# A change to a kernel

A Trainium2 kernel in Tile. Each change is traced through the code before it is run; then its result is given, and at the end why.

## The inputs

The reference program's inputs, by name, type and shape:

~~~text
x: float32 [2, 256, 256]
ctx_1024: float32 [2, 4096, 256]
mask_BxS2_bk0: bool [2, 4096]
mask_BxS2_ik0: int32 [2, 4096]
L0_xattn_Wq: float32 [256, 256]
L0_xattn_bq: float32 [256]
L0_xattn_Wk: float32 [256, 256]
L0_xattn_bk: float32 [256]
L0_xattn_Wv: float32 [256, 256]
L0_xattn_bv: float32 [256]
L0_xattn_Wo: float32 [256, 256]
L0_xattn_bo: float32 [256]
L0_attn_scale1: float32 [256]
L0_attn_scale2: float32 [256]
L0_attn_gamma: float32 [256]
L0_attn_qkv_w: float32 [768, 256]
L0_attn_proj_w: float32 [256, 256]
L0_attn_proj_b: float32 [256]
L0_attn_conv1_w: float32 [512, 256]
L0_attn_conv1_b: float32 [512]
L0_attn_conv2_w: float32 [256, 512]
L0_attn_conv2_b: float32 [256]
L0_ffn_w1_w: float32 [1024, 256]
L0_ffn_w1_s: float32 [1024]
L0_ffn_w2_w: float32 [1024, 256]
L0_ffn_w2_s: float32 [1024]
L0_ffn_h1_w: float32 [1024, 1024]
L0_ffn_h1_s: float32 [1024]
L0_ffn_h2_w: float32 [1024, 1024]
L0_ffn_h2_s: float32 [1024]
L0_ffn_w3_w: float32 [256, 1024]
L0_ffn_w3_s: float32 [256]
L1_xattn_Wq: float32 [256, 256]
L1_xattn_bq: float32 [256]
L1_xattn_Wk: float32 [256, 256]
L1_xattn_bk: float32 [256]
L1_xattn_Wv: float32 [256, 256]
L1_xattn_bv: float32 [256]
L1_attn_Wq: float32 [256, 256]
L1_attn_Wk: float32 [256, 256]
L1_attn_Wv: float32 [256, 256]
L1_attn_gamma: float32 [1]
L1_ffn_gate_w: float32 [8, 256]
L1_ffn_w_gate: float32 [8, 128, 256]
L1_ffn_w_up: float32 [8, 128, 256]
L1_ffn_w_down: float32 [8, 256, 128]
L2_xattn_Wq: float32 [256, 256]
L2_xattn_bq: float32 [256]
L2_xattn_Wk: float32 [256, 256]
L2_xattn_bk: float32 [256]
L2_xattn_Wv: float32 [256, 256]
L2_xattn_bv: float32 [256]
L2_attn_W_k: float32 [256, 256]
L2_attn_W_v: float32 [256, 256]
L2_attn_W_o: float32 [256, 256]
L2_ffn_router_w: float32 [256, 8]
L2_ffn_router_b: float32 [8]
L2_ffn_routed_w1: float32 [8, 256, 128]
L2_ffn_routed_w3: float32 [8, 256, 128]
L2_ffn_routed_w2: float32 [8, 128, 256]
L2_ffn_shared_w1: float32 [2, 256, 128]
L2_ffn_shared_w3: float32 [2, 256, 128]
L2_ffn_shared_w2: float32 [2, 128, 256]
L3_xattn_q_w: float32 [256, 256]
L3_xattn_q_b: float32 [256]
L3_xattn_k_w: float32 [256, 256]
L3_xattn_k_b: float32 [256]
L3_xattn_v_w: float32 [256, 256]
L3_xattn_v_b: float32 [256]
L3_attn_Wq: float32 [256, 256]
L3_attn_Wk: float32 [256, 256]
L3_attn_Wv: float32 [512, 256]
L3_attn_Wg: float32 [512, 256]
L3_attn_Wo: float32 [256, 512]
L3_attn_gnorm_w: float32 [128]
L3_ffn_wq: float32 [256, 256]
L3_ffn_bq: float32 [256]
L3_ffn_wk: float32 [256, 256]
L3_ffn_bk: float32 [256]
L3_ffn_wv: float32 [256, 256]
L3_ffn_bv: float32 [256]
L3_ffn_wo: float32 [256, 256]
L3_ffn_bo: float32 [256]
L3_ffn_ln1_g: float32 [256]
L3_ffn_ln1_b: float32 [256]
L3_ffn_ln2_g: float32 [256]
L3_ffn_ln2_b: float32 [256]
L3_ffn_wr: float32 [256, 8]
L3_ffn_w1: float32 [8, 256, 1024]
L3_ffn_b1: float32 [8, 1024]
L3_ffn_w2: float32 [8, 1024, 256]
L3_ffn_b2: float32 [8, 256]
~~~

## The kernel

This version passes the check below. Parts that the changes do not touch are left out, as marked.

~~~python
from contextlib import ExitStack, contextmanager
import numpy as np
import concourse.bacc as bacc
import concourse.bass as bass
import concourse.tile as tile
from concourse import mybir
from concourse.bass_utils import run_bass_kernel_spmd
F32 = mybir.dt.float32
F32R = mybir.dt.float32r
U8 = mybir.dt.uint8
I32 = mybir.dt.int32
AF = mybir.ActivationFunctionType
ALU = mybir.AluOpType
AX = mybir.AxisListType
PSUM = bass.MemoryType.PSUM
DRAM = bass.MemoryType.DRAM
P = 128
B, S, D, L = 2, 256, 256, 4096
NTOK = B * S
NT = NTOK // P
HEADS, HD = 16, 16
STRIP = 32
GRP = 4
SLOT = 1024
BIG = 1.0e30
def rows128(m):
    r, n = m.shape
    return m.reshape(r // P, P, n).transpose(1, 0, 2)
def half_swapped(w):
    return np.roll(w.reshape(4, 2, 32, -1), 1, axis=1).reshape(w.shape)
def experts(w):
    return w.transpose(1, 0, 2).reshape(w.shape[1], -1)
def _slots():
    s = []
    def slot(*parts):
        s.append(parts)
    def two(name, n, layout):
        for i in range(2):
            slot((f"{name}.{i}", 2, n, lambda a, i=i: layout(a)[:, :, i * n : (i + 1) * n]))
    def deep(name, layout):
        for i in range(2):
            slot((f"{name}.{i}", 4, 256, lambda a, i=i: layout(a)[:, 4 * i : 4 * i + 4]))
# ... lines 43 to 59 left out
    for h in ("h1", "h2"):
        for i in range(8):
            slot((f"f0.{h}.{i}", 8, 128, lambda a, h=h, i=i: rows128(a[f"L0_ffn_{h}_w"].T)[:, :, i * P : (i + 1) * P]))
    deep("f0.w3", lambda a: rows128(a["L0_ffn_w3_w"].T))
    for x, key in (("x1", "L1_xattn"), ("x2", "L2_xattn")):
        slot(
# ... lines 66 to 87 left out
    two("f2.w1", 512, lambda a: rows128(experts(a["L2_ffn_routed_w1"])))
    two("f2.w3", 512, lambda a: rows128(experts(a["L2_ffn_routed_w3"])))
    deep("f2.w2", lambda a: a["L2_ffn_routed_w2"].transpose(1, 0, 2))
    slot(
# ... lines 92 to 115 left out
SLOTS = _slots()
COLS = [
# ... lines 118 to 144 left out
ROWS = [
# ... lines 146 to 148 left out
    ("a0.gamma", 256, "L0_attn_gamma"),
    ("f0.w3", 256, "L0_ffn_w3_s"),
    ("x1.bv", 256, "L1_xattn_bv"),
    ("x2.bv", 256, "L2_xattn_bv"),
# ... lines 153 to 162 left out
def _consts():
    p = np.arange(P)
    eye = np.eye(P, dtype=np.float32)
    tri = (p[:, None] <= p[None, :]).astype(np.float32)
    diag = (p[:, None] // HD == p[None, :] // HD).astype(np.float32)
    slot = np.broadcast_to(p.astype(np.float32), (P, P))
# ... lines 169 to 179 left out
    return [
        ("eye", eye),
        ("first", first),
        ("tri", tri),
# ... lines 184 to 190 left out
def _places(sizes):
    at, places = 0, {}
    for name, n in sizes:
        places[name] = (at, n)
        at += n
    return places, at
COL_AT, NCOL = _places([(n, k) for n, k, _ in COLS])
ROW_AT, NROW = _places([(n, k) for n, k, _ in ROWS])
CONST_AT, NCONST = _places([(n, c.shape[1]) for n, c in _consts()])
def host_arrays(a):
    w = np.zeros((len(SLOTS), P, SLOT), np.float32)
    for i, parts in enumerate(SLOTS):
        at = 0
        for _, r, n, layout in parts:
# ... lines 205 to 207 left out
    for name, k, layout in COLS:
        v = layout(a)
        cols[:, COL_AT[name][0] : COL_AT[name][0] + k] = v.reshape(k, P).T if v.ndim == 1 else v.reshape(P, k)
    ctx = a["ctx_1024"].reshape(B * L, D)
    return {
# ... lines 213 to 219 left out
        "rows": np.concatenate([a[key].reshape(-1) for _, _, key in ROWS])[None, :],
        "consts": np.ascontiguousarray(np.concatenate([c for _, c in _consts()], axis=1)),
    }
class Pair:
    def __init__(self, h, l, both=None):
        self.h, self.l, self.both = h, l, both
    def __getitem__(self, at):
        return Pair(self.h[at], self.l[at])
    def rearrange(self, *a, **k):
        return Pair(self.h.rearrange(*a, **k), self.l.rearrange(*a, **k))
    @property
    def shape(self):
        return self.h.shape
class Lane:
    def __init__(self, top, name, side):
        self.top, self.name, self.side = top, name, side
        self.tc, self.nc, self.ins = top.tc, top.nc, top.ins
        self.sm = top.ctx.enter_context(self.tc.tile_pool(name=f"{name}sm", bufs=2))
        self.n, self.flip = 0, 0
        self.mm_tags, self.mm_turn = ["mm"], 0
        self.score_tags, self.score_turn = [(self, "mm")], 0
    def t(self, pool, shape, tag, dt=F32, **k):
        self.n += 1
        return pool.tile(shape, dt, tag=tag, name=f"{self.name}{tag}_{self.n}", **k)
    def t2(self, pool, shape, tag, **k):
        both = self.t(pool, [shape[0], 2] + list(shape[1:]), tag, F32R, **k)
        return Pair(both[:, 0], both[:, 1], both)
    @contextmanager
    def pool(self, name, **k):
        with self.tc.tile_pool(name=f"{self.name}{name}", side=self.side, **k) as pool:
            yield pool
    def mm(self):
        self.mm_turn = (self.mm_turn + 1) % len(self.mm_tags)
        return self.t(self.ps, [P, 512], self.mm_tags[self.mm_turn])
    def mm2(self):
        return self.mm().rearrange("p (a n) -> p a n", a=2)
    @staticmethod
    def slot(name):
        return next((i, s) for i, s in enumerate(SLOTS) if s[0][0] == name)
    def weights(self, *names, lo=None):
        wraw, wp = self.wraw, self.wp
        i, parts = self.slot(names[0])
        assert tuple(x[0] for x in parts) == names
        used = sum(r * n for _, r, n, _ in parts)
        raw = self.t(wraw, [P, SLOT], "wr")[:, :used]
        self.nc.sync.dma_start(raw, self.ins["w"][i, :, :used])
        w = self.t2(wp, [P, SLOT], "w")[:, :used]
        self.split(w, raw, lo=lo or self.top.w_lo())
        got, at = [], 0
        for _, r, n, _ in parts:
            got.append([w[:, at + k * n : at + (k + 1) * n] for k in range(r)])
            at += r * n
        return got
    def weights_plain(self, name, pool):
        i, ((_, r, n, _),) = self.slot(name)
        raw = self.t(pool, [P, SLOT], "wplain", bufs=6)
        self.nc.sync.dma_start(raw, self.ins["w"][i])
        return raw.rearrange("p (a n) -> p a n", a=r)
    def col(self, name, i=0, n=1):
        at = COL_AT[name][0] + i
        return self.top.cols[:, at : at + n]
    def row(self, name, pool, tag=None):
        at, n = ROW_AT[name]
        r = self.t(pool, [P, n], tag or f"row_{name}", bufs=1)
        self.nc.sync.dma_start(r, self.ins["rows"][0:1, at : at + n].to_broadcast([P, n]))
        return r
    def const(self, pool, name):
        at, n = CONST_AT[name]
        c = self.t(pool, [P, n], f"c_{name}", bufs=1)
        self.nc.sync.dma_start(c, self.ins["consts"][:, at : at + n])
        return c
    def copy(self, out, in_):
        self.flip ^= 1
        if self.flip:
            self.nc.vector.tensor_copy(out, in_)
        else:
            self.nc.scalar.copy(out, in_)
    def split(self, dst, src, bias=None, scale=None, lo=None):
        nc = self.nc
        if scale is not None:
            nc.scalar.activation(dst.h, src, AF.Copy, scale=scale)
            nc.vector.scalar_tensor_tensor(dst.l, src, scale, dst.h, ALU.mult, ALU.subtract)
        elif bias is not None:
            nc.scalar.activation(dst.h, src, AF.Identity, bias=bias)
            nc.vector.scalar_tensor_tensor(dst.l, src, bias, dst.h, ALU.add, ALU.subtract)
        else:
            nc.scalar.copy(dst.h, src)
            if lo is nc.gpsimd:
                lo.tensor_tensor(dst.l, src, dst.h.bitcast(F32), ALU.subtract)
            else:
                nc.vector.tensor_sub(dst.l, src, dst.h)
    def mm3(self, out, a, b, start, stop):
        for i, (x, y) in enumerate(((a.h, b.h), (a.h, b.l), (a.l, b.h))):
            self.nc.tensor.matmul(out, lhsT=x, rhs=y, start=start and i == 0, stop=stop and i == 2)
    def power(self, out, in_):
        self.nc.gpsimd.tensor_tensor(out, in_, self.top.mhalf[:, : in_.shape[1]], ALU.pow)
    def layernorm(self, x, pool, tag="xn", bufs=1, second=None):
        nc = self.nc
        st = self.t(self.sm, [P, 2, 6], "bn_st")
        mv = self.t(self.sm, [P, 2, 2], "bn_mv")
        for i in range(2):
            nc.vector.bn_stats(st[:, i, :], x[:, i, :])
            nc.vector.bn_aggr(mv[:, i, :], st[:, i, :])
        n = 2 if second is None else 4
        ve = self.t(self.sm, [P, n], f"bn_ve{n}")
        if second is not None:
            nc.vector.tensor_scalar(ve[:, 2:], mv[:, :, 1], second[1], second[2], ALU.mult, ALU.add)
        nc.vector.tensor_scalar(ve[:, :2], mv[:, :, 1], 1e-5, None, ALU.add)
        rs = self.t(self.sm, [P, n], f"bn_rs{n}")
        self.power(rs, ve)
        xn = [self.t(pool, [P, 2, D], tag, bufs=bufs)]
        if second is not None:
            xn.insert(0, self.t(pool, [P, 2, D], second[0], bufs=bufs))
        for j, y in enumerate(xn):
            r = rs[:, n - 2 - 2 * j :]
            for i in range(2):
                nc.vector.tensor_scalar(y[:, i, :], x[:, i, :], mv[:, i, 0:1], r[:, i : i + 1], ALU.subtract, ALU.mult)
        return xn[0] if second is None else xn[::-1]
    def transpose2(self, x, c):
        ps = self.mm2()
        for a in range(2):
            for i in range(2):
                self.nc.tensor.transpose(ps[:, a, i * P : (i + 1) * P], x[:, i, (c + a) * P : (c + a + 1) * P], self.top.eye)
        return ps
    def transposed(self, x, pool, tag, n=2, scale=None, bias=None, plain=None, bufs=1):
        nc = self.nc
        xT = self.t2(pool, [P, n, S], tag, bufs=bufs)
        for c in range(0, n, 2):
            ps = self.transpose2(x, c)
            if scale is not None:
                u = self.t(pool, [P, 2, S], tag + "s", bufs=1)
                for a in range(2):
                    if bias is None:
                        nc.vector.tensor_scalar(u[:, a, :], ps[:, a, :], self.col(scale, c + a), None, ALU.mult)
                    else:
                        nc.vector.tensor_scalar(u[:, a, :], ps[:, a, :], self.col(scale, c + a), self.col(bias, c + a), ALU.mult, ALU.add)
                ps = u
            if plain is not None:
                nc.scalar.copy(plain[:, c : c + 2, :], ps)
            self.split(xT[:, c : c + 2, :], ps)
        return xT
    def proj_t(self, w, xT, m, n=2):
        ps = self.mm2()
        for a in range(n):
            for c, wc in enumerate(w):
                self.mm3(ps[:, a, :], wc[:, (m + a) * P : (m + a + 1) * P], xT[:, c, :], c == 0, c == len(w) - 1)
        return ps
    def proj(self, w, xT):
        ps = self.mm2()
        for t in range(2):
            for c, wc in enumerate(w):
                self.mm3(ps[:, t, :], xT[:, c, t * P : (t + 1) * P], wc, c == 0, c == len(w) - 1)
        return ps
    def proj_t_split(self, w, xT, pool, tag, bias=None, scale=None, **k):
        out = self.t2(pool, [P, 2, S], tag, **k)
        ps = self.proj_t(w, xT, 0)
        if bias is None:
            self.split(out, ps, scale=scale)
        else:
            for m in range(2):
                self.split(out[:, m, :], ps[:, m, :], self.col(bias, m))
        return out
    @staticmethod
    def pair(r):
        return r.unsqueeze(1).to_broadcast([P, 2, r.shape[1]])
    def add_rows(self, x, row, pool, tag="xb"):
        xb = self.t(pool, [P, 2, D], tag, bufs=1)
        self.nc.gpsimd.tensor_tensor(xb, x, self.pair(row), ALU.add)
        return xb
    def dram(self, shape, name):
        return self.t(self.top.dram, shape, name)
    ADD = 3 * HD
    def to_dram(self, pair, dst):
        self.nc.sync.dma_start(dst.rearrange("r m p n -> p r m n"), pair.both.bitcast(F32))
    def rows_from(self, x, at, n, src, step=1):
        to = x[at : at + step * (n - 1) + 1 : step].bitcast(F32)
        self.nc.sync.dma_start(to, src.bitcast(F32) if src.dtype == F32R else src)
    def stack(self, x, src, heads, parts, at=0, step=1):
        for i, r in enumerate(parts):
            part = src[r].rearrange("m (h d) n -> d (m h) n", d=HD)
            self.rows_from(x, at + i * HD * step, HD, part[:, heads, :], step)
    KEYS, QUERIES = (0, 0, 1), (0, 1, 0)
    def stack_tile(self, pool, tag, n, ones=(), heads=GRP):
        x = self.t(pool, [P, heads, n], tag, F32R, bufs=1)
        self.nc.gpsimd.memset(x.bitcast(F32), 0.0)
        for at, k in ones:
            for j in range(0, heads, GRP):
                self.rows_from(x[:, j : j + GRP, :].rearrange("p j n -> p (j n)"), at, k, self.top.fill_d[:k, : GRP * n])
        return x
    def shift_rows(self, mp, nm, qs, step=1):
        nc, n = self.nc, nm.shape[2]
        both = self.t(self.sm, [P, 2, 2, n], f"sh_both{n}", F32R)
        nc.vector.tensor_copy(both[:, :, 0, :], nm)
        nc.vector.tensor_sub(both[:, :, 1, :], nm, both[:, :, 0, :].bitcast(F32))
        both = both.bitcast(F32)
        def rest(tie=lambda inst: None):
            ps = self.mm()
            for t in range(2):
                tie(nc.tensor.transpose(ps[: 2 * n, t * P : (t + 1) * P], both[:, t, :, :].rearrange("p a j -> p (a j)"), self.top.eye))
            sh = self.t(mp, [2 * n, S], "sh_row", F32R, bufs=1)
            nc.vector.tensor_copy(sh, ps[: 2 * n, :S])
            for q, at in qs:
                self.rows_from(q, at, 2, sh, step)
        return rest
    def mh_scores(self, mp, keys, queries, scale, tie=lambda inst: None, between=lambda: None):
        nc = self.nc
        p = self.t(mp, [P, GRP, S], "p", bufs=self.p_bufs)
        for a in range(0, GRP, 2):
            ps = self.score()
            for j in range(2):
                tie(nc.tensor.matmul(ps[:, j, :], lhsT=keys(a + j), rhs=queries(a + j), start=True, stop=True))
            self.last_exp = nc.scalar.activation(p[:, a : a + 2, :], ps, AF.Exp, scale=scale)
            between()
        return p
    def mh_values(self, p, v, acc, start, stop, after=None, tie=lambda inst: None):
        for j in range(GRP):
            inst = self.nc.tensor.matmul(acc[STRIP * j : STRIP * j + v(j).shape[1], :S], lhsT=v(j), rhs=p[:, j, :], start=start, stop=stop)
            tie(inst)
            if after is not None:
                order = mybir.DependencyInfo(mybir.DependencyClass.Sync, mybir.DependencyReason.DATA)
                self.tc.add_manual_dep(inst.ins, after.ins.name, order, reason="together")
    def score(self):
        self.score_turn = (self.score_turn + 1) % len(self.score_tags)
        lane, tag = self.score_tags[self.score_turn]
        return lane.t(lane.ps, [P, 512], tag).rearrange("p (a n) -> p a n", a=2)
    def mh_finish(self, g, acc, o, full=True):
        nc = self.nc
        self.ot_turn ^= 1
        oT = self.ots[self.ot_turn]
        if full:
            nc.vector.tensor_copy(oT, acc[:, :S])
        else:
            for j in range(GRP):
                nc.vector.tensor_copy(oT[STRIP * j : STRIP * j + HD + 1, :], acc[STRIP * j : STRIP * j + HD + 1, :S])
        def rest(tie=lambda inst: None):
            ps = self.mm()
            for t in range(2):
                tie(nc.tensor.transpose(ps[:, t * P : (t + 1) * P], oT[:, t * P : (t + 1) * P], self.top.eye))
            ps4 = ps[:, :S].rearrange("p (t j r) -> p t j r", t=2, j=4)
            ri = self.t(self.sm, [P, 2, 4], "mh_ri")
            nc.vector.reciprocal(ri, ps4[:, :, :, HD])
            nc.vector.tensor_mul(
                o[:, :, g * 64 : (g + 1) * 64].rearrange("p t (j d) -> p t j d", j=4),
                ps4[:, :, :, :HD],
                ri.unsqueeze(3).to_broadcast([P, 2, 4, HD]),
            )
        return rest
    def mh_tiles(self, mp):
        self.ots = [self.t(mp, [P, S], f"ot{i}", bufs=1) for i in range(2)]
        self.ot_turn = 0
        for x in self.ots:
            self.nc.gpsimd.memset(x, 0.0)
class Perceiver:
    def __init__(self, ctx, tc, ins, out):
        self.ctx, self.tc, self.nc, self.ins, self.out = ctx, tc, tc.nc, ins, out
        pool = lambda name, **k: ctx.enter_context(tc.tile_pool(name=name, **k))
        self.fix = pool("fix", bufs=1)
        self.xs = pool("x", bufs=2)
        self.dram = pool("dram", bufs=1, space=DRAM)
        self.a, self.x = Lane(self, "a", "left"), Lane(self, "x", "right")
        self.w_turn = 0
    def w_lo(self):
        self.w_turn += 1
        return self.nc.gpsimd if self.w_turn % 2 else None
    def new_x(self, b):
        return self.a.t(self.xs, [P, 2, D], f"x{b}")
    UN = 512
    CK = 256
    JOIN = 4
    def x_queries(self, xp, n, x):
        k, nc = self.a, self.nc
        pre, scale = f"x{n}", (1.0 / 16.0, 1.0, 4.0)[n]
        wq, wk = k.weights(f"{pre}.wq", f"{pre}.wk")
        qkT = self.x.t2(xp, [P, 2, S], "qkT", bufs=2)
        qb, fill = (self.x.t(self.x.sm, [P, 2], tag) for tag in ("qb", "fill"))
        with k.pool("xq", bufs=1) as ap:
            xnT = k.transposed(k.layernorm(x, ap), ap, "xnT")
            qf = k.t(ap, [P, 2, S], "qf")
            ps = k.proj_t(wq, xnT, 0)
            for m in range(2):
                nc.scalar.activation(qf[:, m, :], ps[:, m, :], AF.Identity, bias=k.col(f"{pre}.bq", m))
            qT = k.t2(ap, [P, 2, S], "qT")
            k.split(qT, qf)
            k.split(qkT, k.proj_t(wk, qT, 0), scale=scale)
            psb = k.mm()
            for i in range(2):
                for c in range(2):
                    nc.tensor.matmul(psb[:, i : i + 1], lhsT=qf[:, c, i * P : (i + 1) * P], rhs=k.col(f"{pre}.bk", c), start=c == 0, stop=c == 1)
            nc.vector.tensor_scalar(qb, psb[:, :2], scale, None, ALU.mult)
            if n == 0:
                nc.vector.tensor_scalar(fill, qb, -1.0, -1.0e9, ALU.mult, ALU.add)
        return qkT, qb, fill
    def xattn_mean(self, xp, n, b, queries):
        k, nc = self.x, self.nc
        masked = n == 0
        n_u, n_h = L // self.UN, self.UN // self.CK
        qkT, qb, fill = queries
        ctxT = self.ins["ctxT"].rearrange("(c p) n -> p c n", p=P)
        joined = [None, None]
        prep = self.PREP.get((n, b), ())
        if prep:
            w3 = k.weights("x3.wk", "x3.wv")
        for u in range(n_u):
            v = u % self.JOIN
            if v == 0:
                nm = [k.t(k.sm, [P, self.JOIN], f"nm{q}") for q in range(2)]
                su = [k.t(k.sm, [P, self.JOIN], f"su{q}") for q in range(2)]
                ou = [k.t(xp, [P, self.JOIN, D], f"ou{q}", bufs=1) for q in range(2)]
            if masked:
                gone = k.t(xp, [P, self.UN], "gone", U8, bufs=2)
                at = u * self.UN
                nc.sync.dma_start(gone, self.ins["keep"][b : b + 1, at : at + self.UN].to_broadcast([P, self.UN]))
                nc.vector.tensor_scalar(gone, gone, 0.0, None, ALU.is_equal)
            kx, vx = [], []
            for h in range(n_h):
                at = b * L + u * self.UN + h * self.CK
                for got, name in ((kx, "kx"), (vx, "vx")):
                    both = k.t(xp, [P, 2, 2, self.CK], name, F32R, bufs=self.KV_BUFS[name])
                    got.append(Pair(both[:, 0], both[:, 1]))
                    raw = k.t(xp, [P, 2, self.CK], "raw", bufs=self.KV_BUFS["raw"])
                    if name == "kx":
                        nc.sync.dma_start(raw, ctxT[:, :, at : at + self.CK])
                    else:
                        nc.sync.dma_start(raw, self.ins["ctx"][at : at + self.CK, :].rearrange("(k p) d -> p k d", p=P))
                    k.split(got[h], raw, lo=nc.gpsimd if self.POOL[name] else None)
            for q in range(2):
                ps = k.t(k.ps, [P, self.UN], "s")
                for h in range(n_h):
                    for c in range(2):
                        k.mm3(ps[:, h * self.CK : (h + 1) * self.CK], qkT[:, c, q * P : (q + 1) * P], kx[h][:, c, :], c == 0, c == 1)
                if masked:
                    nc.vector.copy_predicated(ps, gone, fill[:, q : q + 1].to_broadcast([P, self.UN]))
                nc.vector.tensor_reduce(nm[q][:, v : v + 1], ps, axis=AX.X, op=ALU.max, negate=True)
                p = k.t(xp, [P, self.UN], "p", bufs=2)
                nc.scalar.activation(p, ps, AF.Exp, bias=nm[q][:, v : v + 1], accum_out=su[q][:, v : v + 1])
                pst = k.mm()
                for t in range(self.UN // P):
                    nc.tensor.transpose(pst[:, t * P : (t + 1) * P], p[:, t * P : (t + 1) * P], self.eye)
                pT = k.t2(xp, [P, self.UN], "pT", bufs=2)
                k.split(pT, pst)
                acc = k.mm()[:, :D]
                for t in range(self.UN // P):
                    k.mm3(acc, pT[:, t * P : (t + 1) * P], vx[t // 2][:, t % 2, :], t == 0, t == self.UN // P - 1)
                nc.scalar.copy(ou[q][:, v, :], acc)
            if u in prep:
                self.prep(xp, b, u, kx, *w3)
            if v == self.JOIN - 1:
                for q in range(2):
                    joined[q] = self.join(xp, q, nm[q], su[q], ou[q], qb, joined[q])
        ps = k.mm2()
        for q in range(2):
            _, total, o = joined[q]
            r = k.t(k.sm, [P, 1], "ur")
            nc.vector.reciprocal(r, total)
            nc.vector.tensor_scalar(o, o, r, None, ALU.mult)
            for c in range(2):
                nc.tensor.transpose(ps[:, c, q * P : (q + 1) * P], o[:, c * P : (c + 1) * P], self.eye)
        oT = k.t2(xp, [P, 2, S], "qA", bufs=1)
        k.split(oT, ps)
        return oT
    def join(self, xp, q, nm, su, ou, qb, more):
        k, nc = self.x, self.nc
        n = self.JOIN
        e = k.t(k.sm, [P, n + 1], f"ue{q}")
        nc.vector.tensor_scalar(e[:, :n], nm, -1.0, qb[:, q : q + 1], ALU.mult, ALU.add)
        if more is not None:
            nc.vector.tensor_scalar(e[:, n : n + 1], more[0], -1.0, None, ALU.mult)
            n += 1
        m = k.t(k.sm, [P, 1], f"um{q}")
        nc.vector.tensor_reduce(m, e[:, :n], axis=AX.X, op=ALU.max, negate=True)
        nc.scalar.activation(e[:, :n], e[:, :n], AF.Exp, bias=m)
        se = k.t(k.sm, [P, n], f"us{q}{n}")
        nc.vector.tensor_mul(se[:, : self.JOIN], su, e[:, : self.JOIN])
        if more is not None:
            nc.vector.tensor_mul(se[:, n - 1 : n], more[1], e[:, n - 1 : n])
        total = k.t(k.sm, [P, 1], f"ut{q}")
        nc.vector.reduce_sum(total, se, axis=AX.X)
        if more is None:
            o = k.t(xp, [P, D], f"o{q}", bufs=1)
            nc.vector.tensor_scalar(o, ou[:, 0, :], e[:, 0:1], None, ALU.mult)
        else:
            o = more[2]
            nc.vector.tensor_scalar(o, o, e[:, n - 1 : n], None, ALU.mult)
            nc.vector.scalar_tensor_tensor(o, ou[:, 0, :], e[:, 0:1], o, ALU.mult, ALU.add)
        for u in range(1, self.JOIN):
            nc.vector.scalar_tensor_tensor(o, ou[:, u, :], e[:, u : u + 1], o, ALU.mult, ALU.add)
        return m, total, o
    def xattn(self, xp, n, b, x, queries):
        k, nc = self.x, self.nc
        pre = f"x{n}"
        oT = self.xattn_mean(xp, n, b, queries)
        y = self.new_x(b)
        if n == 0:
            wv, wo = k.weights("x0.wv", "x0.wo")
            xb = k.add_rows(x, k.row("x0.bo", xp, "bias"), xp, "xn")
            oT = k.proj_t_split(wv, oT, xp, "pT", bias="x0.bv", bufs=2)
            w = wo
        else:
            (w,) = k.weights(f"{pre}.wv")
            xb = k.add_rows(x, k.row(f"{pre}.bv", xp, "bias"), xp, "xn")
        nc.vector.tensor_add(y, k.proj(w, oT), xb)
        return y
    def prep_alone(self, xp, *stage):
        k, nc = self.x, self.nc
        b, units = self.ALONE.get(stage, (0, ()))
        if not units:
            return
        w3 = k.weights("x3.wk", "x3.wv")
        ctxT = self.ins["ctxT"].rearrange("(c p) n -> p c n", p=P)
        for u in units:
            kx = []
            for h in range(self.UN // self.CK):
                at = b * L + u * self.UN + h * self.CK
                both = k.t(xp, [P, 2, 2, self.CK], "kx", F32R, bufs=self.KV_BUFS["kx"])
                kx.append(Pair(both[:, 0], both[:, 1]))
                raw = k.t(xp, [P, 2, self.CK], "raw", bufs=self.KV_BUFS["raw"])
                nc.sync.dma_start(raw, ctxT[:, :, at : at + self.CK])
                k.split(kx[h], raw, lo=nc.gpsimd)
            self.prep(xp, b, u, kx, *w3)
    def prep(self, xp, b, u, kx, wk, wv):
        k, nc = self.x, self.nc
        for m in range(2):
            ps = k.mm()
            for h, x in enumerate(kx):
                for d in range(2):
                    k.mm3(ps[:, h * self.CK : (h + 1) * self.CK], wk[d][:, m * P : (m + 1) * P], x[:, d, :], d == 0, d == 1)
            kk = k.t2(xp, [P, self.UN], "kvk", bufs=1)
            k.split(kk, ps, k.col("x3.bk", m))
            for dst, part in ((self.kh_d, kk.h), (self.kl_d, kk.l)):
                nc.sync.dma_start(dst[b, u, :HD, 8 * m : 8 * m + 8, :].rearrange("d h n -> h d n"), part.bitcast(F32))
        v = k.t(xp, [P, 4, self.UN // P, GRP, HD + 1], "kvv", bufs=1)
        nc.gpsimd.memset(v[:, :, :, :, HD], 1.0)
        for h, x in enumerate(kx):
            ps = k.mm2()
            for t in range(2):
                for d in range(2):
                    k.mm3(ps[:, t, :], x[:, d, t * P : (t + 1) * P], wv[d], d == 0, d == 1)
            for t in range(2):
                k.copy(v[:, :, 2 * h + t, :, :HD], ps[:, t, :].rearrange("p (g j d) -> p g j d", g=4, j=GRP))
        nc.sync.dma_start(self.v_d[b, :, :, u, :].rearrange("g p n -> p g n"), v.rearrange("p g k j r -> p g (k j r)"))
    RMS = 256.0**0.5 + 1e-6
    def rmsnorm_t(self, x, ap, scale):
        k, nc = self.a, self.nc
        ss = k.t(k.sm, [P, 2], "ss")
        xr = k.t(ap, [P, 2, D], "xr")
        for i in range(2):
            nc.scalar.activation(xr[:, i, :], x[:, i, :], AF.Square, accum_out=ss[:, i : i + 1])
        rn = k.t(k.sm, [P, 2], "rn")
        k.power(rn, ss)
        for i in range(2):
            nc.vector.tensor_scalar(xr[:, i, :], x[:, i, :], rn[:, i : i + 1], self.RMS, ALU.mult, ALU.mult)
        return k.transposed(xr, ap, "xrT", scale=scale)
    def l0_attn(self, b, x):
# ... lines 673 to 677 left out
        with k.pool("a0", bufs=1) as ap:
# ... lines 679 to 687 left out
            nc.scalar.activation(sq, k.proj_t(wq, xrT, 0), AF.Square)
            nc.scalar.activation(qT, sq, AF.Exp, scale=-0.5)
            kx = k.t(ap, [P, 2, D], "kx")
            vx = k.t(ap, [P, 2, 2, 2, P], "vx")
            nc.gpsimd.memset(vx[:, :, :, 1, :], 1.0)
            for i in range(2):
                ps = k.mm()
                for c in range(2):
                    k.mm3(ps, xrT[:, c, i * P : (i + 1) * P], wkv[c], c == 0, c == 1)
                sq = k.t(ap, [P, 2, S], "sq", bufs=2)
                nc.scalar.activation(sq[:, 0, :], ps[:, :256], AF.Square)
                nc.scalar.activation(kx[:, i, :], sq[:, 0, :], AF.Exp, scale=-0.5)
                nc.vector.tensor_copy(vx[:, i, :, 0, :], ps[:, 256:].rearrange("p (c n) -> p c n", c=2))
            kv = k.t(ap, [P, 2, 256], "kv")
            ps = k.mm2()
            for c in range(2):
                for t in range(2):
                    nc.tensor.matmul(ps[:, c, :], lhsT=kx[:, t, c * P : (c + 1) * P], rhs=vx[:, t, c, :, :].rearrange("p a n -> p (a n)"), start=t == 0, stop=t == 1)
            nc.vector.tensor_mul(
                kv.rearrange("p c (a n) -> p (c a) n", a=2),
                ps.rearrange("p c (a n) -> p (c a) n", a=2),
                diag.unsqueeze(1).to_broadcast([P, 4, P]),
            )
            o = k.t(ap, [P, 2, D], "sq", bufs=2)
            for i in range(2):
                ps = k.mm()
                for c in range(2):
                    nc.tensor.matmul(ps[:, c * 256 : (c + 1) * 256], lhsT=qT[:, c, i * P : (i + 1) * P], rhs=kv[:, c, :], start=True, stop=True)
                ps5 = ps.rearrange("p (c a h d) -> p c a h d", c=2, a=2, h=8)
                den = k.t(k.sm, [P, 2, 8], "den")
# ... lines 718 to 720 left out
                nc.vector.tensor_mul(
                    o[:, i, :].rearrange("p (c h d) -> p c h d", c=2, h=8),
                    ps5[:, :, 0, :, :],
                    z.unsqueeze(3).to_broadcast([P, 2, 8, HD]),
                )
            oT = k.transposed(o, ap, "oT")
# ... lines 727 to 730 left out
            yrT = self.rmsnorm_t(y, ap, "a0.s2")
            hT = k.t2(ap, [P, 4, S], "hT")
            hf = k.t(ap, [P, 4, S], "vx")
            for m in range(0, 4, 2):
                ps = k.proj_t(conv1, yrT, m)
                for a in range(2):
                    nc.scalar.activation(hf[:, m + a, :], ps[:, a, :], AF.Gelu, bias=k.col("a0.b1", m + a))
            for m in range(0, 4, 2):
                k.split(hT[:, m : m + 2, :], hf[:, m : m + 2, :])
            base = k.t(ap, [P, 2, D], "kx")
            nc.gpsimd.tensor_tensor(base, x, y, ALU.add)
            nc.gpsimd.tensor_tensor(base, base, k.pair(b2), ALU.add)
# ... lines 743 to 747 left out
    def l0_ffn(self, b, x):
# ... lines 749 to 753 left out
        with k.pool("f0", bufs=2) as fp:
            xnT = k.transposed(k.layernorm(x, fp), fp, "xnT")
            h = k.t2(fp, [P, 8, S], "h")
            for m in range(0, 8, 2):
                psg = k.proj_t(w1[m // 4], xnT, m % 4)
# ... lines 759 to 762 left out
                for a in range(2):
                    nc.vector.scalar_tensor_tensor(u[:, a, :], psu[:, a, :], self.w12[:, m + a : m + a + 1], g[:, a, :], ALU.mult, ALU.mult)
                k.split(h[:, m : m + 2, :], u)
            for name in ("h1", "h2"):
                h2 = k.t2(fp, [P, 8, S], "h")
                for f in range(0, 8, 2):
                    ps = k.mm2()
                    u = k.t(fp, [P, 2, S], "u")
                    for a in range(2):
                        (w,) = k.weights(f"f0.{name}.{f + a}")
                        for c, wc in enumerate(w):
                            k.mm3(ps[:, a, :], wc, h[:, c, :], c == 0, c == 7)
                        nc.scalar.activation(u[:, a, :], ps[:, a, :], AF.Gelu, scale=k.col(f"f0.{name}", f + a))
                    k.split(h2[:, f : f + 2, :], u)
                h = h2
            w3 = k.weights("f0.w3.0")[0] + k.weights("f0.w3.1")[0]
            s3 = k.row("f0.w3", fp)
            out = self.new_x(b)
            u = k.t(fp, [P, 2, D], "u")
            nc.vector.tensor_mul(u, k.proj(w3, h), k.pair(s3))
            nc.gpsimd.tensor_tensor(out, u, x, ALU.add)
        return out
    def tanh_half(self, g, ps, m=None):
        nc = self.nc
        if m is None:
            nc.scalar.activation(g, ps, AF.Tanh, scale=0.5)
        else:
            for a in range(2):
                nc.scalar.activation(g[:, a, :], ps[:, a, :], AF.Tanh, scale=self.w1h[:, m + a : m + a + 1])
        nc.vector.scalar_tensor_tensor(g, g, 1.0, ps, ALU.add, ALU.mult)
    def l1_attn(self, b, x):
# ... lines 794 to 796 left out
        with k.pool("a1", bufs=1) as ap:
# ... lines 798 to 801 left out
            gT = k.proj_t_split(wk, xnT, ap, "gT")
            h = k.t2(ap, [P, 2, D], "h")
            k.split(h, k.proj(wv, xnT))
            base = k.t(ap, [P, 2, D], "base")
            nc.gpsimd.tensor_tensor(base, x, xn, ALU.add)
            out = self.new_x(b)
            ps = k.proj([fT[:, c, :] for c in range(2)], gT)
            nm = k.t(k.sm, [P, 2], "nm2")
            nc.vector.tensor_reduce(nm, ps, axis=AX.X, op=ALU.max, negate=True)
            p = k.t(ap, [P, 2, S], "p")
            su = k.t(k.sm, [P, 2], "su2")
            for t in range(2):
                nc.scalar.activation(p[:, t, :], ps[:, t, :], AF.Exp, bias=nm[:, t : t + 1], accum_out=su[:, t : t + 1])
            ri = k.t(k.sm, [P, 2], "ri2")
            nc.vector.reciprocal(ri, su)
            pT = k.transposed(p, ap, "pT")
            pso = k.proj([h[:, s, :] for s in range(2)], pT)
            u = k.t(ap, [P, 2, D], "u")
            for t in range(2):
                nc.vector.tensor_scalar(u[:, t, :], pso[:, t, :], ri[:, t : t + 1], gamma, ALU.mult, ALU.mult)
            nc.gpsimd.tensor_tensor(out, u, base, ALU.add)
        return out
    def logits(self, k, xnT, gate, bias=None, out=None):
        w = k.col(gate, 0, 16).rearrange("p (c e) -> p c e", c=2)
        ps = k.mm()[:, :16].rearrange("p (t e) -> p t e", t=2)
        for i in range(2):
            for c in range(2):
                self.nc.tensor.matmul(ps[:, i, :], lhsT=xnT[:, c, i * P : (i + 1) * P], rhs=w[:, c, :], start=c == 0, stop=c == 1)
        lg = k.t(k.sm, [P, 2, 8], "lg") if out is None else out
        if bias is None:
            self.nc.vector.tensor_copy(lg, ps)
        else:
            self.nc.vector.tensor_add(lg, ps, bias.unsqueeze(1).to_broadcast([P, 2, 8]))
        return lg
    @staticmethod
    def wide(v):
        return v.unsqueeze(2).to_broadcast([P, v.shape[1], 8])
    def first_max(self, v, tag, hot=None):
        k, nc, nt = self.a, self.nc, v.shape[1]
        mx = k.t(k.sm, [P, nt], f"fm{nt}_{tag}")
        nc.vector.reduce_max(mx, v, axis=AX.X)
        at = k.t(k.sm, [P, nt, 8], f"fm{nt}_at")
        nc.vector.tensor_tensor(at, v, self.wide(mx), ALU.is_equal)
        nc.vector.tensor_mul(at, at, self.first.unsqueeze(1).to_broadcast([P, nt, 8]))
        most = k.t(k.sm, [P, nt], f"fm{nt}_most")
        nc.vector.reduce_max(most, at, axis=AX.X)
        if hot is None:
            hot = k.t(k.sm, [P, nt, 8], f"fm{nt}_hot_{tag}")
        nc.vector.tensor_tensor(hot, at, self.wide(most), ALU.is_equal)
        return mx, hot
    def without(self, v, hot):
        k, nt = self.a, v.shape[1]
        out = k.t(k.sm, [P, nt, 8], f"without{nt}")
        self.nc.vector.scalar_tensor_tensor(out, hot, -BIG, v, ALU.mult, ALU.add)
        return out
    def along(self, fp, g):
        k, nc = self.a, self.nc
        ps = k.mm()
        for i in range(2):
            nc.tensor.transpose(ps[0:8, i * P : (i + 1) * P], g[:, i, :], self.eye)
        row = k.t(fp, [8, S], "grow", bufs=1)
        nc.vector.tensor_scalar(row, ps[0:8, :S], 0.5, None, ALU.mult)
# ... lines 864 to 866 left out
        for e in range(0, 8, 4):
            at = slice(e * S, (e + 4) * S)
            nc.sync.dma_start(out[:, e : e + 4, :].rearrange("p e n -> p (e n)"), d[:, at].to_broadcast([P, 4 * S]))
        return out
    def glu(self, fp, h, wg, wu, xT, m, gate=None):
# ... lines 872 to 877 left out
        if gate is None:
            nc.vector.scalar_tensor_tensor(u, psu, 0.5, g, ALU.mult, ALU.mult)
        else:
            nc.gpsimd.tensor_tensor(g, g, gate, ALU.mult)
            nc.vector.tensor_mul(u, psu, g)
        k.split(h, u)
    def experts_weights(self, g, u, d):
        k = self.a
        wg, wu = [None, None], [None, None]
        for i in range(2):
            (wg[i],) = k.weights(f"{g}.{i}")
            (wu[i],) = k.weights(f"{u}.{i}")
        return wg, wu, lambda: k.weights(f"{d}.0")[0] + k.weights(f"{d}.1")[0]
    def l1_ffn(self, b, x):
        k, nc = self.a, self.nc
        wg, wu, wd = self.experts_weights("f1.wg", "f1.wu", "f1.wd")
        with k.pool("f1", bufs=2) as fp:
            xn = k.layernorm(x, fp)
            xf = k.t(fp, [P, 2, S], "xf", bufs=1)
            k.copy(xf, k.transpose2(xn, 0))
            top, hot = self.first_max(self.logits(k, xf, "f1.gate"), "a")
            gates = self.along(fp, hot)
# ... lines 900 to 977 left out
        w1, w3, w2 = self.experts_weights("f2.w1", "f2.w3", "f2.w2")
# ... lines 979 to 1006 left out
    N_C = L // 1024
    RING = 7
    Q_SETS = 3
    LEAD = 1
    WIDE = 12
    STEPS = 17
    LATER = 8
    EARLY = 3
# ... lines 1015 to 1046 left out
    def x3_queries(self, b, x):
        k = self.a
        (wq,) = k.weights("x3.wq")
        with k.pool("x3q", bufs=1) as ap:
            xnT = k.transposed(k.layernorm(x, ap), ap, "xnT")
            k.to_dram(k.proj_t_split(wq, xnT, ap, "qT", bias="x3.bq"), self.q_d[b])
# ... lines 1053 to 1056 left out
        state, out, full, later = {}, {}, [], []
        tie, step, steps = lambda inst: None, 1, iter(())
        def place(at):
            i, c = divmod(at, n_c)
            b, g = divmod(i, GRP)
            return b, g, c, i
        def max_steps(at, k=k):
# ... lines 1064 to 1106 left out
        def finished(rest, b, g):
            rest(tie)
            at = slice(64 * g, 64 * g + 64)
            o = out[b][:, :, at]
            nc.gpsimd.tensor_tensor(o, o, xs[b][:, :, at], ALU.add)
            nc.gpsimd.tensor_tensor(o, o, k.pair(bv[:, at]), ALU.add)
            if g == GRP - 1:
                full.append((b, out[b]))
        def advance(n=1):
            for _ in range(n):
                next(steps, None)
                for x in later[:]:
                    x[0] -= 1
                    if not x[0]:
                        later.remove(x)
                        x[1]()
        ahead = n_c + self.LEAD
        for at in range(self.EARLY):
# ... lines 1125 to 1127 left out
        xp = self.late
        bv = k.row("x3.bv", xp)
        k.mh_tiles(xp)
        for at in range(self.EARLY, n_c):
# ... lines 1132 to 1135 left out
        for at in range(n_c, ahead):
            steps = max_steps(at)
            advance(self.STEPS)
        last = None
        self.tied = None
        for at in range(n):
# ... lines 1142 to 1164 left out
    def tie(self, inst):
        if self.tied is not None:
            order = mybir.DependencyInfo(mybir.DependencyClass.NoSync, mybir.DependencyReason.DATA)
            self.tc.add_manual_dep(inst.ins, self.tied.ins.name, order, reason="in turn")
        self.tied = inst
    @staticmethod
    def a3_weights(k):
        w = k.weights("a3.wq", "a3.wqs") + k.weights("a3.wk", "a3.wks")
        return w + k.weights("a3.wv") + k.weights("a3.wg")
# ... lines 1174 to 1237 left out
    def f3_tiles(self, k, ap):
        nc = self.nc
        v = k.t(ap, [P, 2, HEADS, STRIP], "v")
        nc.gpsimd.memset(v, 0.0)
        nc.gpsimd.memset(v[:, :, :, HD], 1.0)
        qs, ks = (k.t(ap, [P, HEADS, S], tag, F32R) for tag in "qk")
        for x, at, src in ((ks, k.ADD, 2), (qs, k.ADD, 4)):
            to = x[at:].rearrange("p j n -> p (j n)").rearrange("p (a n) -> p a n", a=2).bitcast(F32)
            nc.sync.dma_start(to, self.fill_d[src : src + P - at].unsqueeze(1).to_broadcast([P - at, 2, GRP * 512]))
        k.mh_tiles(ap)
        return qs, ks, v
# ... lines 1249 to 1297 left out
        sm = lambda tag, *n: k.t(pool, [P, NT, *n], tag)
        m = sm("r_m", 2, 8)
        mx, _ = self.first_max(lg, "a", m[:, :, 0, :])
# ... lines 1301 to 1308 left out
        nm = sm("r_nm", 2, 8)
# ... lines 1310 to 1317 left out
        su = sm("r_su")
        nc.vector.reduce_sum(su, pr, axis=AX.X)
# ... lines 1320 to 1324 left out
        nc.vector.reduce_sum(w, pk, axis=AX.X)
        den = sm("r_den")
        nc.vector.reduce_sum(den, w, axis=AX.X)
# ... lines 1328 to 1337 left out
        tri, ones, slot = consts
# ... lines 1339 to 1342 left out
        ps = [[k.mm() for _ in range(2)] for _ in range(2)]
# ... lines 1344 to 1362 left out
        acc = [k.t(k.ps, [P, 512], "acc").rearrange("p (t d) -> p t d", t=2) for _ in range(2)]
# ... lines 1364 to 1398 left out
    PREP = {(2, 1): range(2, 8)}
    ALONE = {(0, 1): (0, range(8)), (2, 1): (1, range(0, 2))}
    KV_BUFS = {"kx": 3, "vx": 3, "raw": 4}
    POOL = {"kx": 1, "vx": 1}
    @contextmanager
    def psum(self, lane, **tags):
        with self.tc.tile_pool(name=f"{lane.name}ps{lane.n}", bufs=1, space=PSUM, side=lane.side) as pool:
            lane.ps = PoolTags(pool, tags)
            yield
    def run(self):
        nc, a, x = self.nc, self.a, self.x
        self.eye = a.const(self.fix, "eye")
# ... lines 1411 to 1428 left out
        def af(n, b):
            for stage in blocks[n]:
                xb[b] = stage(b, xb[b])
            if n == 2:
                self.x3_queries(b, xb[b])
            else:
                xq[b] = self.x_queries(xp, n + 1, xb[b])
# ... lines 1436 to 1483 left out
        with self.psum(a, mm=6, acc=2), a.pool("wraw", bufs=4) as a.wraw, a.pool("w", bufs=7) as a.wp, a.pool("f3m", bufs=1) as pool:
            self.moe(h2, lg, a.t(pool, [P, NT, D], "out"), base, consts, pool)
class PoolTags:
    def __init__(self, pool, bufs):
        self.pool, self.bufs = pool, bufs
    def tile(self, shape, dt, tag, name):
        return self.pool.tile(shape, dt, tag=tag, name=name, bufs=self.bufs[tag])
def kernel(**inputs):
    arrays = host_arrays({k: np.asarray(v) for k, v in inputs.items()})
    nc = bacc.Bacc("TRN2", target_bir_lowering=False, num_devices=1)
    ins = {n: nc.dram_tensor(f"in_{n}", a.shape, mybir.dt.from_np(a.dtype), kind="ExternalInput").ap() for n, a in arrays.items()}
    out = nc.dram_tensor("out", (NTOK, D), F32, kind="ExternalOutput").ap()
    with tile.TileContext(nc, schedule_with_timeline_sim=True) as tc, ExitStack() as ctx:
        Perceiver(ctx, tc, ins, out).run()
    r = run_bass_kernel_spmd(nc, [{f"in_{n}": a for n, a in arrays.items()}], core_ids=[0])
    return r.results[0]["out"].reshape(B, S, D)
~~~

## The check

Each version is built for the chip and then run in the instruction-level simulator with its race detector on. The run must end, and the outputs must be finite and agree with the reference within bounds. A version can fail by a data race, a semaphore race, a deadlock, NaN or inf, wrong values, a read of memory that it has not written, or a refusal by the build. The simulator fills memory that was never written with NaN and refuses most reads of bytes that still belong to an earlier tile. Tile gives a tile its slot at its first write; tiles of one tag take their slots in the order in which the code first writes them, while other ready work may be reordered; a deadlock over slots is found when the kernel is built.

## Change 1, to the kernel above

~~~diff
--- before.py
+++ after.py
@@ -308,9 +308,9 @@
                 lo.tensor_tensor(dst.l, src, dst.h.bitcast(F32), ALU.subtract)
             else:
                 nc.vector.tensor_sub(dst.l, src, dst.h)
-    def mm3(self, out, a, b, start, stop):
+    def mm3(self, out, a, b, start, stop, tie=lambda inst: None):
         for i, (x, y) in enumerate(((a.h, b.h), (a.h, b.l), (a.l, b.h))):
-            self.nc.tensor.matmul(out, lhsT=x, rhs=y, start=start and i == 0, stop=stop and i == 2)
+            tie(self.nc.tensor.matmul(out, lhsT=x, rhs=y, start=start and i == 0, stop=stop and i == 2))
     def power(self, out, in_):
         self.nc.gpsimd.tensor_tensor(out, in_, self.top.mhalf[:, : in_.shape[1]], ALU.pow)
     def layernorm(self, x, pool, tag="xn", bufs=1, second=None):
@@ -469,6 +469,15 @@
         self.ot_turn = 0
         for x in self.ots:
             self.nc.gpsimd.memset(x, 0.0)
+class Turns:
+    def __init__(self, tc):
+        self.tc, self.last = tc, {}
+    def put(self, inst):
+        engine = inst.ins.engine
+        if engine in self.last:
+            order = mybir.DependencyInfo(mybir.DependencyClass.NoSync, mybir.DependencyReason.DATA)
+            self.tc.add_manual_dep(inst.ins, self.last[engine].ins.name, order, reason="in turn")
+        self.last[engine] = inst
 class Perceiver:
     def __init__(self, ctx, tc, ins, out):
         self.ctx, self.tc, self.nc, self.ins, self.out = ctx, tc, tc.nc, ins, out
@@ -485,6 +494,7 @@
         return self.a.t(self.xs, [P, 2, D], f"x{b}")
     UN = 512
     CK = 256
+    TIES = True
     JOIN = 4
     def x_queries(self, xp, n, x):
         k, nc = self.a, self.nc
@@ -519,53 +529,80 @@
         prep = self.PREP.get((n, b), ())
         if prep:
             w3 = k.weights("x3.wk", "x3.wv")
-        for u in range(n_u):
-            v = u % self.JOIN
-            if v == 0:
-                nm = [k.t(k.sm, [P, self.JOIN], f"nm{q}") for q in range(2)]
-                su = [k.t(k.sm, [P, self.JOIN], f"su{q}") for q in range(2)]
-                ou = [k.t(xp, [P, self.JOIN, D], f"ou{q}", bufs=1) for q in range(2)]
+        state, puts = {}, []
+        order = Turns(self.tc) if self.TIES else None
+        tie = order.put if order else lambda inst, *a: inst
+        def load(u):
             if masked:
                 gone = k.t(xp, [P, self.UN], "gone", U8, bufs=2)
                 at = u * self.UN
                 nc.sync.dma_start(gone, self.ins["keep"][b : b + 1, at : at + self.UN].to_broadcast([P, self.UN]))
                 nc.vector.tensor_scalar(gone, gone, 0.0, None, ALU.is_equal)
-            kx, vx = [], []
-            for h in range(n_h):
-                at = b * L + u * self.UN + h * self.CK
-                for got, name in ((kx, "kx"), (vx, "vx")):
+                state["gone", u] = gone
+            for name in ("kx", "vx"):
+                state[name, u] = []
+                for h in range(n_h):
+                    at = b * L + u * self.UN + h * self.CK
                     both = k.t(xp, [P, 2, 2, self.CK], name, F32R, bufs=self.KV_BUFS[name])
-                    got.append(Pair(both[:, 0], both[:, 1]))
                     raw = k.t(xp, [P, 2, self.CK], "raw", bufs=self.KV_BUFS["raw"])
                     if name == "kx":
                         nc.sync.dma_start(raw, ctxT[:, :, at : at + self.CK])
                     else:
                         nc.sync.dma_start(raw, self.ins["ctx"][at : at + self.CK, :].rearrange("(k p) d -> p k d", p=P))
-                    k.split(got[h], raw, lo=nc.gpsimd if self.POOL[name] else None)
-            for q in range(2):
-                ps = k.t(k.ps, [P, self.UN], "s")
-                for h in range(n_h):
-                    for c in range(2):
-                        k.mm3(ps[:, h * self.CK : (h + 1) * self.CK], qkT[:, c, q * P : (q + 1) * P], kx[h][:, c, :], c == 0, c == 1)
-                if masked:
-                    nc.vector.copy_predicated(ps, gone, fill[:, q : q + 1].to_broadcast([P, self.UN]))
-                nc.vector.tensor_reduce(nm[q][:, v : v + 1], ps, axis=AX.X, op=ALU.max, negate=True)
-                p = k.t(xp, [P, self.UN], "p", bufs=2)
-                nc.scalar.activation(p, ps, AF.Exp, bias=nm[q][:, v : v + 1], accum_out=su[q][:, v : v + 1])
-                pst = k.mm()
-                for t in range(self.UN // P):
-                    nc.tensor.transpose(pst[:, t * P : (t + 1) * P], p[:, t * P : (t + 1) * P], self.eye)
-                pT = k.t2(xp, [P, self.UN], "pT", bufs=2)
-                k.split(pT, pst)
-                acc = k.mm()[:, :D]
-                for t in range(self.UN // P):
-                    k.mm3(acc, pT[:, t * P : (t + 1) * P], vx[t // 2][:, t % 2, :], t == 0, t == self.UN // P - 1)
-                nc.scalar.copy(ou[q][:, v, :], acc)
-            if u in prep:
-                self.prep(xp, b, u, kx, *w3)
+                    x = Pair(both[:, 0], both[:, 1])
+                    k.split(x, raw, lo=nc.gpsimd if self.POOL[name] else None)
+                    state[name, u].append(x)
+        def scores(i):
+            u, q = divmod(i, 2)
+            v = u % self.JOIN
+            if q == 0:
+                load(u)
+                if v == 0:
+                    state["sums", u // self.JOIN] = [
+                        [k.t(k.sm, [P, self.JOIN], f"nm{q}") for q in range(2)],
+                        [k.t(k.sm, [P, self.JOIN], f"su{q}") for q in range(2)],
+                        [k.t(xp, [P, self.JOIN, D], f"ou{q}", bufs=1) for q in range(2)],
+                    ]
+            nm, su, _ = state["sums", u // self.JOIN]
+            ps = k.t(k.ps, [P, self.UN], "s")
+            for h in range(n_h):
+                for c in range(2):
+                    k.mm3(ps[:, h * self.CK : (h + 1) * self.CK], qkT[:, c, q * P : (q + 1) * P], state["kx", u][h][:, c, :], c == 0, c == 1, tie)
+            if masked:
+                tie(nc.vector.copy_predicated(ps, state["gone", u], fill[:, q : q + 1].to_broadcast([P, self.UN])))
+            tie(nc.vector.tensor_reduce(nm[q][:, v : v + 1], ps, axis=AX.X, op=ALU.max, negate=True))
+            p = k.t(xp, [P, self.UN], "p", bufs=2)
+            tie(nc.scalar.activation(p, ps, AF.Exp, bias=nm[q][:, v : v + 1], accum_out=su[q][:, v : v + 1]))
+            state["p", i] = p
+        def turned(i):
+            p, pst = state.pop(("p", i)), k.mm()
+            for t in range(self.UN // P):
+                tie(nc.tensor.transpose(pst[:, t * P : (t + 1) * P], p[:, t * P : (t + 1) * P], self.eye))
+            pT = k.t2(xp, [P, self.UN], "pT", bufs=2)
+            tie(nc.scalar.copy(pT.h, pst))
+            tie(nc.vector.tensor_sub(pT.l, pst, pT.h))
+            state["pT", i] = pT
+        def values(i):
+            u, q = divmod(i, 2)
+            v = u % self.JOIN
+            nm, su, ou = state["sums", u // self.JOIN]
+            pT, vx = state.pop(("pT", i)), state["vx", u]
+            acc = k.mm()[:, :D]
+            for t in range(self.UN // P):
+                k.mm3(acc, pT[:, t * P : (t + 1) * P], vx[t // 2][:, t % 2, :], t == 0, t == self.UN // P - 1, tie)
+            tie(nc.scalar.copy(ou[q][:, v, :], acc))
+            if q == 1 and u in prep:
+                self.prep(xp, b, u, state["kx", u], *w3)
             if v == self.JOIN - 1:
-                for q in range(2):
-                    joined[q] = self.join(xp, q, nm[q], su[q], ou[q], qb, joined[q])
+                joined[q] = self.join(xp, q, nm[q], su[q], ou[q], qb, joined[q])
+        n = 2 * n_u
+        for i in range(n + 2):
+            if i < n:
+                scores(i)
+            if 1 <= i <= n:
+                turned(i - 1)
+            if i >= 2:
+                values(i - 2)
         ps = k.mm2()
         for q in range(2):
             _, total, o = joined[q]
~~~

### Trace

1. Hunks in order.
 - `mm3` gains `tie`, called on each of its three matmuls. The default does nothing.
 - `Turns` keeps the last instruction per engine and adds a NoSync edge from each tied instruction to it.
 - `TIES = True` is added.
 - `xattn_mean` becomes `load(u)`, `scores(i)`, `turned(i)`, `values(i)`, with i = 2u + q and a lag of one and two turns. Tags touched: "gone" (2 bufs), "kx" (3), "vx" (3), "raw" (4), "s", "p" (2), "pT" (2), the mm tags, "nm"/"su" (2), "ou" (1).
 - Raw loads now run kx, kx, vx, vx instead of alternating.
 - The local `n` becomes 2 * n_u = 16.

2. Names. `masked` and `prep` are computed before `n = 2 * n_u`, and the closures use `masked`, `n_h`, `b`, `prep`. Nothing printed after the loop in this method reads `n` as a stage number. The comprehension variable `q` in `state["sums", ...]` is local to the comprehension. The shadowing does no harm.

3. Operands. `tie(nc.scalar.copy(pT.h, pst))` and `tie(nc.vector.tensor_sub(pT.l, pst, pT.h))` are the two instructions that `split` issued with no scale, bias or lo. The subtraction has one PSUM input and one SBUF input, inside the one-PSUM-input limit that the Trainium skill's PSUM page gives for VectorE. Each score matmul group still opens with start on c == 0 and ends before the next group opens in the same bank.

4. Turns by hand. i=0: load(0), scores(0). i=1: scores(1), turned(0). i=2: load(1), scores(2), turned(1), values(0). i=3: scores(3), turned(2), values(1). i=14: load(7), scores(14), turned(13), values(12). i=16: turned(15), values(14). i=17: values(15). All 16 items get each stage once.

5. "p" with 2 bufs: p(i) is written at turn i, and p(i-1) is read by `turned(i-1)` in the same turn. p(i+1) takes the slot of p(i-1), whose reader is earlier in the code. "pT": pT(i-1) is written while pT(i-2) awaits `values(i-2)`, so two are live and two suffice.

6. Sums across the JOIN boundary. Group 0 ends with u=3. values(6) at i=8 joins q=0, and values(7) at i=9 joins q=1. Group 1's `nm`, `su` are first written at scores(8) and scores(9), the second buffer of each tag. `ou` has one buffer, but the tile takes its slot at its first write, in values(8) at i=10, after both joins read the old ones. Each join reads columns 0..3 of its own q, all written by then. This one holds.

7. "vx" with 3 bufs, no prep (for example n=0, b=0). Unit 0 holds two slots, and load(1) at i=2 asks for two more. The second must wait for unit 0's tiles, last read by values(1) at i=3. Does that wait close a loop? values(1) follows scores(2), turned(1), values(0), scores(3), turned(2) on the tied queue. Those need kx of unit 1 and vx of unit 0, not the delayed vx tile. The load's split carries no tie, so it can be scheduled later. "raw" has four slots; the delayed one holds one until its split runs, and the kx raws come earlier. No loop here, only a stall.

8. "kx" with 3 bufs, no prep. Unit u's tiles are last read by scores(2u+1) at turn 2u+1. load(u+1) at turn 2u+2 needs a fourth tile, which gets a slot once those matmuls finish. Closed by code order.

9. "kx" with prep. `PREP = {(2, 1): range(2, 8)}`, so units 2..7 also have `self.prep(xp, b, u, state["kx", u], *w3)`, called in `values` when q == 1. For u=2 that is values(5), at turn 7. load(3) runs at turn 6, a turn earlier in the code. Formerly prep(2) stood before the loads of unit 3; that order has been inverted.

10. Slot count at turn 6: kx[2][0] and kx[2][1] are held, because prep(2) reads both (`for h, x in enumerate(kx)`). kx[3][0] takes the third slot. kx[3][1] needs a fourth and must wait for prep(2)'s matmuls to finish reading a unit 2 tile. Could earlier units free one more? Units 0 and 1 have already left; the total is three.

11. Can prep(2) run before kx[3][1] is written? scores(6) at turn 6 reads `state["kx", u][h]` for h = 0 and 1, so it needs kx[3][1]. p(6) follows from it. turned(6), at turn 7, writes its `k.mm()` tile from p(6). Then values(5) takes an mm tile for acc, and only after those does prep(2) take its mm tiles (two by `k.mm()`, two by `k.mm2()`). Tiles of one tag are first written in code order, so with the default `["mm"]` prep(2)'s first matmul cannot precede turned(6)'s transposes, which need kx[3][1].

12. Does that hang on the mm tags, which `run` (partly left out) might change? The ties give a second path: values(5)'s matmuls are tied on TensorE behind scores(6), scores(7) and turned(6). values(5)'s acc is the mm tile just before prep's four, and prep's calls go round the list, so with one to four tags one of them shares the acc's tag. Releasing either kx[2] tile needs the whole of prep's reads: the last `k.mm2()` loop reads kx[2][1], and kx[2][0] is read in both `m` turns and the first v loop, three mm tiles. The single default tag closes the cycle directly, and two or three tags still close it.

13. The cycle for u=2: write of kx[3][1] → release of a kx[2] tile → prep(2) matmuls → mm order behind turned(6) and values(5) → scores(6) → kx[3][1]. The untied prep matmuls do not escape, since the tag order binds them. Reordering ready work does not help, as no member of the ring is ever ready.

14. Is stage (2, 1) reached? The calls in `run` are left out, but the `PREP` entry, with `ALONE` giving only units 0 and 1 for that batch, is what fills `kh_d`, `kl_d` and `v_d` for units 2..7. The passing kernel needs it.

15. Remaining places: `gone` has two buffers, and unit u's is last read at turn 2u+1, before load(u+1). Ties on ACT and DVE follow code order and the data runs the same way. Reads still carry Tile's semaphores, so no race shows.

16. Weighing: races, values and operands come out clean on the printed lines, and the stages without prep only stall on "vx". The ring over the three "kx" slots is certain on every schedule and is met while the slots are being allocated, before any simulation. The forecast is a deadlock over slots, found by the build in xattn_mean for (2, 1), between load(3) and prep(2).

Verdict before the run: it deadlocks (chance of passing: 4 in 100).

### Result

The version deadlocked.

~~~text
DeadlockException: Deadlock detected!
Tile xkvv_1165_10034 (needed by I-10035, InstMemset from kernel.py::688) is waiting for a slot of tag 'kvv' of pool 'xx' (bufs=1); all of that tag's slots are held by xkvv_1129_9849.
Tile xw_1277_10753 (needed by I-10754, InstTensorCopy from kernel.py::306) is waiting for a slot of tag 'w' of pool 'xw' (bufs=2); all of that tag's slots are held by xw_1050_9456, xw_1272_10730.
Tile xkx_1109_9722 (needed by I-9725, InstTensorCopy from kernel.py::306) is waiting for a slot of tag 'kx' of pool 'xx' (bufs=3); all of that tag's slots are held by xkx_1089_9621, xkx_1091_9626, xkx_1107_9717.
Tile xvx_1113_9732 (needed by I-9735, InstTensorCopy from kernel.py::306) is waiting for a slot of tag 'vx' of pool 'xx' (bufs=3); all of that tag's slots are held by xvx_1093_9631, xvx_1095_9636, xvx_1111_9727.
Tile xraw_1137_9893 (needed by I-9894, InstDMACopy from kernel.py::551) is waiting for a slot of tag 'raw' of pool 'xx' (bufs=4); all of that tag's slots are held by xraw_1110_9723, xraw_1114_9733, xraw_1133_9883, xraw_1135_9888.
Tile aw_849_11329 (needed by I-11330, InstTensorCopy from kernel.py::306) is waiting for a slot of tag 'w' of pool 'aw' (bufs=4); all of that tag's slots are held by aw_771_10997, aw_773_11002, aw_845_11319, aw_847_11324.
Tile awr_852_11337 (needed by I-11338, InstDMACopy from kernel.py::265) is waiting for a slot of tag 'wr' of pool 'awraw' (bufs=2); all of that tag's slots are held by awr_848_11327, awr_850_11332.
If the tiles on a line above must be live at the same time, raise bufs= for their tag or give some of them another tag.
  line 1533, in kernel: with tile.TileContext(nc, schedule_with_timeline_sim=True) as tc, ExitStack() as ctx:
~~~

## Trying a fix

Steps 9 to 13 found this fault. The message shows it for tag 'kx' (bufs=3): xkx_1109_9722 waits while xkx_1089_9621, xkx_1091_9626 and xkx_1107_9717 hold all slots. A repair must place `self.prep` before the next `load`, which needs no further slot.

~~~diff
--- before.py
+++ after.py
@@ -575,4 +575,6 @@
             tie(nc.scalar.activation(p, ps, AF.Exp, bias=nm[q][:, v : v + 1], accum_out=su[q][:, v : v + 1]))
             state["p", i] = p
+            if q == 1 and u in prep:
+                self.prep(xp, b, u, state["kx", u], *w3)
         def turned(i):
             p, pst = state.pop(("p", i)), k.mm()
@@ -592,6 +594,4 @@
                 k.mm3(acc, pT[:, t * P : (t + 1) * P], vx[t // 2][:, t % 2, :], t == 0, t == self.UN // P - 1, tie)
             tie(nc.scalar.copy(ou[q][:, v, :], acc))
-            if q == 1 and u in prep:
-                self.prep(xp, b, u, state["kx", u], *w3)
             if v == self.JOIN - 1:
                 joined[q] = self.join(xp, q, nm[q], su[q], ou[q], qb, joined[q])
~~~

prep(u) now ends scores(2u+1), so its mm tiles and its reads of unit u precede load(u+1) in the code, and none of them depends on that load. The second new kx tile can then get its slot. The vx wait remains, but values(2u+1) needs only kx tiles that are now available. No buffer is added. The remaining risk is a second slot ring, through mm or left-out pool sizes in `run`, which the first deadlock hid; it looks small. Chance of passing: 87 in 100.

The patched version passed the check.

The run confirms that calling prep(u) at the end of `scores(2u+1)` ends the deadlock and hides no second one; it did not run on a chip. The patch cures the fault for the check. The lag, the split loads and the ties stay; prep alone gives up its place after `values(2u+1)`, and its mm tiles now come before those of `turned(2u)`. So "must place" in the try is too strict: by the slot count, a fourth `"kx"` buffer would also break this ring, if SBUF has room; no run tested it.

## Why change 1 failed

The deciding rule, from the checker's description, is that tiles of one tag are first written in code order, so prep's `k.mm()` tiles cannot pass those of `turned(6)` and `values(5)`. Before the change, prep(u) stood in the code ahead of the next unit's loads, and three `"kx"` slots were enough.

On a chip. The build stops while the instructions are being ordered, so no program exists and nothing reaches a chip.

The trace in hindsight. The forecast was right, and steps 9 to 13 reached the cause.

Step 12 overstates with "Releasing either kx[2] tile needs the whole of prep's reads". kx[2][0] needs three of prep's four mm tiles, as its own next clause counts, and only kx[2][1] needs the fourth. The ring stands.

Steps 12 and 14 rested on the left-out part of `run`, for the mm tags and for stage (2, 1). The failed build settles that the ring forms, with the holders on `"kx"` that step 10 counts. No line of the message names an mm tile, so that link is read from the code; the patch, which moves only the call of `self.prep`, bears it out. The patched version keeps the split loads and the lag, so its pass shows that step 7's `"vx"` wait is only a stall.

To carry over. When a loop is software-pipelined, list every late reader of each loaded tile, side calls such as prep included, and, if the tag lacks slots for both units, check that no reader whose end must free a slot waits, by data, ties or the order of first writes, for the tile that still needs that slot. A reader may stand after the next unit's load, as `values(2u+1)` does for `"vx"`, when it depends on nothing that needs the delayed tile; placing it before the load, as the patch does with prep, is one way out. Trace shared PSUM tags as well, since untied matmuls are still bound by the order of first writes.
